# A change to a kernel

A Trainium2 kernel in raw Bass. Each change is traced through the code before it is run; then its result is given, and at the end why.

## The inputs

The reference program's inputs, by name, type and shape:

~~~text
x: float32 [1250, 512]
src: int32 [41250]
dst: int32 [41250]
edge_attr_512: float32 [41250, 512]
L0_gnn_virt_h: float32 [1, 512]
L0_gnn_virt_edge_index: int32 [2, 1]
L0_gnn_Wq: float32 [512, 512]
L0_gnn_Wk: float32 [512, 512]
L0_gnn_Wv: float32 [512, 512]
L0_gnn_bn_gamma: float32 [512]
L0_gnn_bn_beta: float32 [512]
L0_mix_w_qkv: float32 [512, 1536]
L0_mix_w_out: float32 [512, 512]
L0_mix_b_out: float32 [512]
L0_ffn_gate_w: float32 [8, 512]
L0_ffn_w1: float32 [8, 512, 128]
L0_ffn_b1: float32 [8, 128]
L0_ffn_w2: float32 [8, 128, 512]
L0_ffn_b2: float32 [8, 512]
L0_ffn_sw1: float32 [512, 512]
L0_ffn_sb1: float32 [512]
L0_ffn_sw2: float32 [512, 512]
L0_ffn_sb2: float32 [512]
L1_gnn_Wm: float32 [512, 512]
L1_gnn_bm: float32 [512]
L1_gnn_Wu: float32 [512, 1024]
L1_gnn_bu: float32 [512]
L1_gnn_gamma: float32 [512]
L1_gnn_beta: float32 [512]
L1_mix_qkv_w: float32 [1536, 512]
L1_mix_qkv_b: float32 [1536]
L1_mix_out_w: float32 [512, 512]
L1_mix_out_b: float32 [512]
L1_mix_ln_gamma: float32 [512]
L1_mix_ln_beta: float32 [512]
L1_ffn_attn_w: float32 [512, 1]
L1_ffn_attn_b: float32 [1]
L1_ffn_gate_w: float32 [512, 8]
L1_ffn_gate_b: float32 [8]
L1_ffn_w1: float32 [8, 512, 256]
L1_ffn_b1: float32 [8, 256]
L1_ffn_w2: float32 [8, 256, 512]
L1_ffn_b2: float32 [8, 512]
~~~

## The kernel

This version passes the check below. Parts that the changes do not touch are left out, as marked.

~~~python
import concourse.bass as bass
from concourse import mybir
from contextlib import ExitStack
import numpy as np
F32 = mybir.dt.float32
F32R = mybir.dt.float32r
BF16 = mybir.dt.bfloat16
FP16 = mybir.dt.float16
I32 = mybir.dt.int32
U32 = mybir.dt.uint32
U16 = mybir.dt.uint16
ALU = mybir.AluOpType
ACT = mybir.ActivationFunctionType
AX = mybir.AxisListType
ds = bass.ds
N = 1250
D = 512
# ... lines 18 to 20 left out
P = 125
NT = N // P
# ... lines 23 to 30 left out
EPS = 1e-5
class Kernel:
    def __init__(self, nc, ctx):
        self.nc, self.ctx = nc, ctx
        self.banks = ctx.enter_context(nc.psum_tensor("banks", [128, 8, 512], F32))
        self.sems = []
    def sem(self, name):
        self.sems.append(self.nc.alloc_semaphore(name=name))
        return self.sems[-1]
    def clear(self):
        self.nc.clear_and_free_semaphores(self.sems)
        self.nc.all_engine_barrier()
# ... lines 43 to 49 stand in the diff
        def sb(name, shape, dt):
            return ctx.enter_context(nc.sbuf_tensor(name, shape, dt))
# ... lines 52 to 67 left out
        oh_s = sb("oh_s", [128, GC, 3 * SW], BF16)
        oh_d = sb("oh_d", [128, GC, P + 1], F32R)
# ... lines 70 to 75 stand in the diff
        s_all = k.sem("s_all")
        s_tab = k.sem("s_tab")
# ... lines 78 to 80 left out
        s_oh = [k.sem(f"s_oh{c}") for c in range(GC)]
        s_use = [k.sem(f"s_use{c}") for c in range(GC)]
# ... lines 83 to 88 stand in the diff
        banks = k.banks
        block = ctx.enter_context(nc.Block())
        edge_h = edge_attr.rearrange("(c p) f -> c p f", p=EC)
        def visits(eng, t):
            v0 = eng.value_load(tab[0:1, 0, ds(t, 1)], min_val=0, max_val=NT * G)
            v1 = eng.value_load(tab[0:1, 1, ds(t, 1)], min_val=1, max_val=NT * G)
            return v0, v1
        @block.sync
        def _(sp):
            sp.dma_start(idx_i[:, 0, :], src).then_inc(s_idx, 16)
            sp.dma_start(idx_i[:, 1, :], dst).then_inc(s_idx, 16)
            sp.wait_ge(s_tab, 1)
            with sp.Fori(0, NT) as t:
                v0, v1 = visits(sp, t)
                shift = sp.value_load(tab[0:1, 2, ds(t, 1)], min_val=0, max_val=2 * NT * G)
                with sp.Fori(v0, v1) as v:
                    g = sp.snap(nc.s_assert_within(v + shift - NT * G, 0, G - 1))
                    for c in range(GC):
# ... lines 107 to 112 stand in the diff
                      allow_small_or_imprecise_dtypes=True)
            pool.iota(iota_t[:, :, :], [[P, NT], [1, P + 1]], base=0, channel_multiplier=0,
                      allow_small_or_imprecise_dtypes=True)
            pool.iota(tcol[:, 0, :, :], [[P, NT], [0, G]], base=0, channel_multiplier=0,
                      allow_small_or_imprecise_dtypes=True)
            pool.iota(tcol[:, 1, :, :], [[P, NT], [0, G]], base=P, channel_multiplier=0,
                      allow_small_or_imprecise_dtypes=True)
            pool.iota(gnum[:, 0, :, :], [[0, NT], [1, G]], base=1, channel_multiplier=0,
# ... lines 121 to 130 left out
            with pool.Fori(0, NT) as t:
                v0, v1 = visits(pool, t)
                with pool.Fori(v0, v1) as v:
                    for c in POOL_LO:
                        pool.wait_ge(s_hi[c], v + 1)
                        pool.wait_ge(s_use[c], v + 1)
                        pool.tensor_tensor(e_lo[:, c, :], raw[:, c, :], e_hi[:, c, :].bitcast(F32),
# ... lines 138 to 144 stand in the diff
            with act.Fori(0, NT) as t:
                v0, v1 = visits(act, t)
                with act.Fori(v0, v1) as v:
                    for c in range(GC):
                        act.wait_ge(s_raw[c], v * 16 + 16)
                        act.wait_ge(s_use[c], v + 1)
                        act.copy(e_hi[:, c, :], raw[:, c, :]).then_inc(s_hi[c], 1)
                act.wait_ge(s_fin, t + 1)
# ... lines 153 to 168 stand in the diff
            dve.tensor_reduce(gext[:, 0, :], dg, AX.X, ALU.max).then_inc(s_prep, 1)
            dve.tensor_reduce(gext[:, 1, :], dg, AX.X, ALU.min, negate=True).then_inc(s_prep, 1)
# ... lines 171 to 173 left out
            def link(ins):
                step[0] += 1
                ins.then_inc(s_prep, 1)
                dve.wait_ge(s_prep, step[0])
# ... lines 178 to 197 left out
            link(dve.tensor_scalar(tab[:, 2, :], lo, float(NT * G), None, ALU.add))
# ... lines 199 to 205 stand in the diff
                shift = dve.value_load(tab[0:1, 2, ds(t, 1)], min_val=0, max_val=2 * NT * G)
                with dve.Fori(v0, v1) as v:
                    g = dve.snap(nc.s_assert_within(v + shift - NT * G, 0, G - 1))
                    for c in range(GC):
                        chunk = ds(g * GC + c, 1)
                        dve.wait_ge(s_use[c], v + 1)
                        dve.tensor_scalar(oh_s[:, c, :], iota_s[:, :], src_f[:, chunk], None, ALU.is_equal)
                        tile_nodes = iota_t[:, ds(t, 1), :].rearrange("p a f -> p (a f)")
# ... lines 214 to 216 left out
                        if c not in POOL_LO:
# ... lines 218 to 227 stand in the diff
                pe.sem_inc(s_use[c], 1)
            pe.sem_inc(s_tr, 1)
            pe.wait_ge(s_tab, 1)
            with pe.Fori(0, NT) as t:
                v0, v1 = visits(pe, t)
                pe.wait_ge(s_ct, t + 1)
                pe.wait_ge(s_es, t + 1)
# ... lines 235 to 250 left out
                pe.matmul(banks[:P, 3, :], zero_b[:, 0:P], zero_b[:, :], start=False, stop=True).then_inc(s_fin, 1)
                pe.wait_ge(s_ct, t + 2)
                pe.wait_ge(s_tre, t + 1)
# ... lines 254 to 257 left out
class Weights:
    def __init__(self, k, sb, name, pieces, stages=2):
        self.pieces, self.stages = [], stages
        for dram, hi, lo in pieces:
            rows = min(max(1, STAGE // hi.shape[-1]), hi.shape[1])
            self.pieces += [((dram, r, rows), hi[:, r:r + rows], lo[:, r:r + rows])
                            for r in range(0, hi.shape[1], rows)] if len(hi.shape) == 3 else [((dram, 0, 0), hi, lo)]
        self.stage = sb(f"{name}_stage", [128, stages, STAGE], F32)
        self.s_in = [k.sem(f"s_{name}_w_in{b}") for b in range(stages)]
        self.s_hi = k.sem(f"s_{name}_w_hi")
        self.s_lo = k.sem(f"s_{name}_w_lo")
    def view(self, n):
        hi = self.pieces[n][1]
        rows, size = hi.shape[0], hi.free_size()
        flat = self.stage[:rows, n % self.stages, 0:size]
        return flat if len(hi.shape) == 2 else flat.rearrange("p (a b) -> p a b", b=hi.shape[-1])
    def load(self, sp, *chosen, first=0, last=None):
        for n, ((dram, r, rows), _, _) in list(enumerate(self.pieces))[first:last]:
# ... lines 276 to 282 left out
    def high(self, act):
        for n, (_, hi, _) in enumerate(self.pieces):
            act.wait_ge(self.s_in[n % self.stages], 16 * (n // self.stages + 1))
            act.copy(hi, self.view(n)).then_inc(self.s_hi, 1)
    def low(self, dve):
        for n, (_, hi, lo) in enumerate(self.pieces):
# ... lines 289 to 291 left out
        for n, (_, hi, lo) in enumerate(self.pieces):
# ... lines 293 to 296 left out
    def wait(self, pe, pieces=None):
# ... lines 298 to 306 left out
class Normed:
    def __init__(self, k, sb, name, x, mean, rstd, ident, bank, affine=None):
        self.k, self.x, self.mean, self.rstd, self.ident, self.bank = k, x, mean, rstd, ident, bank
        self.affine = affine
        self.xn = sb(f"{name}_xn", [P, 2, D], F32)
        self.hi = sb(f"{name}_hi", [128, KT, 2, P], F32R)
        self.lo = sb(f"{name}_lo", [128, KT, 2, P], F32R)
        self.s_xn = k.sem(f"s_{name}_xn")
        self.s_aff = k.sem(f"s_{name}_aff")
        self.s_xt = k.sem(f"s_{name}_xt")
        self.s_hi = k.sem(f"s_{name}_hi")
        self.s_lo = k.sem(f"s_{name}_lo")
        self.s_used = k.sem(f"s_{name}_used")
# ... lines 320 to 345 left out
    def high(self, act, i):
        for h in range(2):
            act.wait_ge(self.s_xt, 2 * i + h + 1)
            act.wait_ge(self.s_used, i + 1)
            act.copy(self.hi[:, :, h, :], self.psum(h)).then_inc(self.s_hi, 1)
# ... lines 351 to 362 left out
def chain(eng, sem, start=0):
    n = [start]
    def link(ins):
        n[0] += 1
# ... lines 367 to 411 stand in the diff
    with ExitStack() as ctx:
        def sb(name, shape, dt):
            return ctx.enter_context(nc.sbuf_tensor(name, shape, dt))
# ... lines 415 to 417 left out
        with ExitStack() as inner:
            def sbi(name, shape, dt):
                return inner.enter_context(nc.sbuf_tensor(name, shape, dt))
# ... lines 421 to 437 left out
            def _(sp):
                w.load(sp)
                late.load(sp)
            @block.gpsimd
            def _(pool):
                pool.memset(vs[:, :, :, DH:DH + 1], 1.0).then_inc(s_one, 1)
                late.split(pool)
# ... lines 445 to 481 left out
            def _(dve):
                dve.sem_inc(s_kl, 2)
                xt.rows(dve, 0)
                w.low(dve)
                xt.low(dve, 0)
                with dve.Fori(0, NP) as i:
                    xt.rows(dve, i + 1)
                    for a in range(4):
                        dve.wait_ge(s_kh, 4 * i + a + 1)
                        for e, (r0, r1) in enumerate(rows):
                            q0, q1 = rows[1 - e]
                            ins = dve.tensor_tensor(kst[q0:q1, 2 * a + e, kcols(i)], banks[r0:r1, 2 + a % 2, 0:2 * P],
                                                    kst[r0:r1, 2 * a + e, kcols(i)].bitcast(F32), ALU.subtract)
                        ins.then_inc(s_kl, 1)
                    xt.low(dve, i + 1)
# ... lines 497 to 507 left out
        on = sb("on", [P, 2, D // 2], F32)
# ... lines 509 to 522 left out
        block = ctx.enter_context(nc.Block())
        rows = ((0, 64), (64, 128))
# ... lines 525 to 591 left out
        def _(act):
# ... lines 593 to 598 left out
            def out(i, h):
# ... lines 600 to 602 left out
                act.copy(so[:, h % 2, :], banks[:DH + 1, 2 + h % 2, 0:2 * P]).then_inc(s_so, 1)
# ... lines 604 to 623 left out
        def _(dve):
# ... lines 625 to 634 left out
            def divide(i, q):
# ... lines 636 to 641 left out
                dve.reciprocal(zr[:, 1], zr[:, 0]).then_inc(s_n, 1)
# ... lines 643 to 687 left out
def batchnorm_phase(k, x, y, ones_n, gamma, beta):
    nc, banks = k.nc, k.banks
    with ExitStack() as ctx:
        def sb(name, shape, dt):
            return ctx.enter_context(nc.sbuf_tensor(name, shape, dt))
# ... lines 693 to 704 left out
        block = ctx.enter_context(nc.Block())
        def tile(a, t):
            return a[:, ds(t, 1), :].rearrange("p a f -> p (a f)")
        @block.sync
        def _(sp):
            sp.dma_start(row[:, 0, :], gamma.partition_broadcast(P)).then_inc(s_row, 16)
            sp.dma_start(row[:, 1, :], beta.partition_broadcast(P)).then_inc(s_row, 16)
        @block.tensor
        def _(pe):
            for t in range(NT):
                ins = pe.matmul(banks[:P, 0, :], ones_n[:P, :P], y[:, t, :], start=t == 0, stop=t == NT - 1)
            ins.then_inc(s_m, 1)
            pe.sem_inc(s_u, 2)
            for t in range(NT):
                pe.wait_ge(s_s, t + 1)
                pe.matmul(banks[:P, 1, :], ones_n[:P, :P], sq[:, t % 2, :], start=t == 0,
                          stop=t == NT - 1).then_inc(s_u, 1)
        @block.scalar
        def _(act):
            with act.Fori(0, NP) as i:
                for h in range(2):
                    act.wait_ge(s_d, 2 * i + h + 1)
                    act.wait_ge(s_u, 2 * i + h + 1)
                    act.activation(sq[:, h, :], tile(y, 2 * i + h), ACT.Square).then_inc(s_s, 1)
            act.wait_ge(s_c, 1)
            act.activation(inv[:, 1, :], inv[:, 0, :], ACT.Sqrt).then_inc(s_v, 1)
# ... lines 731 to 750 left out
        def _(pool):
            with pool.Fori(0, NP) as i:
                for h in range(2):
                    pool.wait_ge(s_o, 4 * i + 3 + h)
                    pool.tensor_tensor(tile(y, 2 * i + h), tile(y, 2 * i + h), tile(x, 2 * i + h),
                                       ALU.add).then_inc(s_p, 1)
def mix_phase(k, name, x, y, mean, rstd, ident, mask, head_cols, head_rows, wqkv, qkv_b, q_cols, wout, out_b, affine=None, base=None):
    nc, banks = k.nc, k.banks
    with ExitStack() as ctx:
        def sb(nm, shape, dt):
            return ctx.enter_context(nc.sbuf_tensor(f"{name}_{nm}", shape, dt))
        def sem(nm):
            return k.sem(f"s_{name}_{nm}")
# ... lines 764 to 768 left out
        rows = sb("rows", [P, 5, D], F32)
# ... lines 770 to 772 left out
        with ExitStack() as inner:
            def sbi(nm, shape, dt):
                return inner.enter_context(nc.sbuf_tensor(nm, shape, dt))
            wk = [sbi(f"{name}_wk{a}", [128, KT, D], F32R) for a in range(2)]
            wv = [sbi(f"{name}_wv{a}", [128, KT, D], F32R) for a in range(2)]
            wo = [sbi(f"{name}_wo{a}", [128, KT, D], F32R) for a in range(2)]
            wsrc = wqkv.rearrange("(c p) f -> p c f", p=128)
            w = Weights(k, sbi, f"{name}k", [
                (wsrc[:, :, D:2 * D], wk[0][:], wk[1][:]), (wsrc[:, :, 2 * D:3 * D], wv[0][:], wv[1][:])], stages=3)
            late = Weights(k, sbi, f"{name}l", [
                (wout.rearrange("(c p) f -> p c f", p=128), wo[0][:], wo[1][:]),
# ... lines 784 to 789 stand in the diff
            ones = sbi(f"{name}_ones", [P, 2], F32)
            kvm = sbi(f"{name}_kvm", [128, KT, 128], F32)
            ksm = sbi(f"{name}_ksm", [128, KT], F32)
            ks8f = sbi(f"{name}_ks8f", [128, KT, H], F32)
            hcol = sbi(f"{name}_hcol", [128, KT, H], F32)
            hrow = sbi(f"{name}_hrow", [H, KT, 128], F32)
            kvt = [sbi(f"{name}_kvt{a}", [128, KT, 128], F32R) for a in range(2)]
# ... lines 797 to 804 left out
            def _(sp):
                sp.dma_start(rows[:, 2, :], out_b.partition_broadcast(P)).then_inc(s_row, 16)
                sp.dma_start(hcol[:, :, :], head_cols).then_inc(s_row, 16)
                sp.dma_start(hrow[:, :, :], head_rows).then_inc(s_row, 16)
                if affine:
                    sp.dma_start(rows[:, 3, :], affine[0].partition_broadcast(P)).then_inc(s_row, 16)
                    sp.dma_start(rows[:, 4, :], affine[1].partition_broadcast(P)).then_inc(s_row, 16)
                if bias:
                    sp.dma_start(rows[:, 0, :], qkv_b[D:2 * D].partition_broadcast(P)).then_inc(s_row, 16)
                    sp.dma_start(rows[:, 1, :], qkv_b[2 * D:3 * D].partition_broadcast(P)).then_inc(s_row, 16)
                    sp.dma_start(bq[:, :], q_cols).then_inc(s_row, 16)
                w.load(sp)
                late.load(sp)
            nrow = 48 + (32 if affine else 0) + (48 if bias else 0)
            @block.gpsimd
            def _(pool):
                pool.memset(ones[:, :], 1.0).then_inc(s_one, 1)
                late.split(pool)
            @block.tensor
            def _(pe):
# ... lines 825 to 851 left out
                for j in range(KT):
# ... lines 853 to 855 left out
                    ins = product(pe, banks[:, 2 + j, :], kvt, wo, lambda a, b, c: (a[:, c, :], b[:, c, :]), [j])
# ... lines 857 to 862 stand in the diff
                    for h in range(2):
                        if bias:
                            act.wait_ge(s_kb, 2 * i + h + 1)
                            src = kf[:, h, :]
                        else:
                            act.wait_ge(s_kp, 2 * i + h + 1)
                            src = banks[:P, 2 + h, :]
                        act.activation(kx[:, h, 0, :], src, ACT.Exp)
                        act.activation(kx[:, h, 1, :], src, ACT.Relu).then_inc(s_ke, 1)
                    for h in range(2):
                        act.wait_ge(s_kf, 2 * i + h + 1)
                        act.copy(kh[:, h, :], kf[:, h, :]).then_inc(s_kh, 1)
                    for h in range(2):
# ... lines 876 to 879 left out
                        act.copy(vh[:, h, :], vf[:, h, :] if bias else banks[:P, 4 + h, :]).then_inc(s_vh, 1)
                    xt.high(act, i + 1)
                act.wait_ge(s_f, 3)
                act.copy(kvt[0][:, :, :], kvm[:, :, :]).then_inc(s_f, 1)
                for j in range(KT):
                    act.wait_ge(s_w, j + 1)
# ... lines 886 to 891 stand in the diff
                w.low(dve)
                xt.low(dve, 0)
                with dve.Fori(0, NP) as i:
# ... lines 895 to 955 left out
        block = ctx.enter_context(nc.Block())
        def tile(a, t):
            return a[:, ds(t, 1), :].rearrange("p a f -> p (a f)")
# ... lines 959 to 999 left out
        def _(act):
            def elu(i):
# ... lines 1002 to 1006 left out
                for f in range(KT):
                    act.wait_ge(s_qf, KT * i + f + 1)
                    act.copy(qp[0][:, f, :], qf[:, f, :]).then_inc(s_qh, 1)
# ... lines 1010 to 1012 left out
            with act.Fori(0, NP) as i:
                act.wait_ge(s_zr, i + 1)
                act.copy(zs[0][:, :], rz[:, 1, :]).then_inc(s_zh, 1)
                act.wait_ge(s_qz, i + 2)
                act.wait_ge(s_o, 2 * i + 1)
                act.copy(qs[0][:, :, :, :].rearrange("p c h n -> p c (h n)"), qz[:, :, :]).then_inc(s_sh, 1)
# ... lines 1019 to 1021 left out
        def _(dve):
# ... lines 1023 to 1043 left out
            with dve.Fori(0, NP) as i:
# ... lines 1045 to 1047 left out
                dve.reciprocal(rz[:, 1, :], rz[:, 0, :]).then_inc(s_zr, 1)
# ... lines 1049 to 1071 left out
        def _(pool):
            pool.sem_inc(s_y, 2)
            with pool.Fori(0, NP) as i:
                for h in range(2):
                    t = 2 * i + h
                    if once is not None:
                        pool.wait_ge(s_b, t + 1)
                    pool.wait_ge(s_t, t + 3)
                    pool.tensor_tensor(tile(y, t), tile(y, t), tmp[:, h, :], ALU.add).then_inc(s_y, 1)
def eps_of(name):
    return {"mix0": 1e-6, "mix1": 1e-8}[name]
def flat(a, t):
    return a[:, ds(t, 1), :].rearrange("p a f -> p (a f)")
def plain(a, b, c):
    return a[:, c, :], b[:, c, :]
def experts_phase(k, x, mean, rstd, ident, sel, gate_w, w1, sw1, w2, sw2, b1_cols, b2_rows):
    nc, banks = k.nc, k.banks
    EX, FT = 8, 12
    with ExitStack() as ctx:
        def sb(nm, shape, dt):
            return ctx.enter_context(nc.sbuf_tensor(f"moe_{nm}", shape, dt))
        def sem(nm):
            return k.sem(f"s_moe_{nm}")
# ... lines 1095 to 1105 left out
            (w1.rearrange("(c p) f -> p c f", p=128), v1[0][:], v1[1][:])])
        late = Weights(k, sb, "moel", [
# ... lines 1108 to 1113 stand in the diff
        iota8 = sb("iota8", [P, EX], F32)
        g1 = sb("g1", [P, 8, 2, EX], F32)
# ... lines 1116 to 1123 left out
        s_ct = sem("ct")
# ... lines 1125 to 1132 left out
        block = ctx.enter_context(nc.Block())
# ... lines 1134 to 1136 left out
        def _(sp):
            sp.dma_start(b1[:, :], b1_cols).then_inc(s_bl, 16)
            sp.dma_start(hp[0:EX, :, :].rearrange("p a b -> p (a b)"), sel[:, 0:4 * P]).then_inc(s_bl, 16)
            sp.dma_start(hr[0:EX, :, :].rearrange("p a b -> p (a b)"), sel[:, 4 * P:8 * P]).then_inc(s_bl, 16)
            sp.dma_start(g1[0:EX, 0:2, :, :].rearrange("p a b c -> p (a b c)")[:, 0:EX * 128 - 8 * P],
                         sel[:, 8 * P:EX * 128]).then_inc(s_bl, 16)
            w.load(sp)
            late.load(sp)
        @block.gpsimd
        def _(pool):
            pool.iota(iota8[:, :], [[1, EX]], base=0, channel_multiplier=0,
                      allow_small_or_imprecise_dtypes=True).then_inc(s_c0, 1)
            late.split(pool)
        @block.tensor
        def _(pe):
# ... lines 1152 to 1156 left out
            with pe.Fori(0, NP) as i:
# ... lines 1158 to 1163 left out
                for q, f in enumerate(order):
                    if q == 3:
# ... lines 1166 to 1169 left out
                        ins.then_inc(s_ct, 1)
# ... lines 1171 to 1184 left out
                for h in range(2):
# ... lines 1186 to 1191 left out
                        ins = product(pe, out, ht, v2, half_of(h), [f], first=False, last=q == FT - 1)
# ... lines 1193 to 1198 stand in the diff
            with act.Fori(0, NP) as i:
                act.wait_ge(s_gs, LINKS * i + 2)
                act.activation(g1[:, 1], g1[:, 0], ACT.Exp).then_inc(s_ge, 1)
                for q in range(FT + 1):
# ... lines 1203 to 1208 left out
                    if q:
# ... lines 1210 to 1214 left out
                        act.copy(ht[0][:, f, :, :].rearrange("p h n -> p (h n)"),
                                 (hp if f < EX else hr)[:, m % 2, :]).then_inc(s_hh, 1)
                xt.high(act, i + 1)
        @block.vector
# ... lines 1219 to 1224 stand in the diff
            dve.tensor_copy(flat_sel[:, 4 * P:8 * P], hr[0:EX, :, :].rearrange("p a b -> p (a b)")).then_inc(s_c0, 1)
# ... lines 1226 to 1233 left out
            with dve.Fori(0, NP) as i:
                xt.rows(dve, i + 1)
                n = [0]
                def link(ins):
                    n[0] += 1
                    ins.then_inc(s_gs, 1)
                    dve.wait_ge(s_gs, LINKS * i + n[0])
# ... lines 1241 to 1266 left out
                dve.wait_ge(s_ct, i + 1)
# ... lines 1268 to 1290 left out
def graph_phase(k, x, y, mean, rstd, ident, deg, counts_d, esum_d, wm, wu, bias_rows, gamma, beta):
    nc, banks = k.nc, k.banks
    with ExitStack() as ctx:
        def sb(nm, shape, dt):
            return ctx.enter_context(nc.sbuf_tensor(f"gn_{nm}", shape, dt))
        def sem(nm):
            return k.sem(f"s_gn_{nm}")
# ... lines 1298 to 1316 left out
        stats = sb("stats", [P, NT, nc.vector.BN_STATS_DIM], F32)
        mv = sb("mv", [P, NT, 2], F32)
# ... lines 1319 to 1324 left out
        s_ag = sem("ag")
# ... lines 1326 to 1335 left out
        s_ln, s_sq, s_f1, s_f2 = sem("ln"), sem("sq"), sem("f1"), sem("f2")
        block = ctx.enter_context(nc.Block())
# ... lines 1338 to 1340 left out
        def _(sp):
            def load(n):
                t = tile_of(sp, n)
                sp.wait_ge(s_cl, n + 1)
                sp.dma_start(cin[:, :, :], counts_d[ds(t, 1), :, :, :].rearrange("t p a d -> (t p) a d")).then_inc(s_in[0], 16)
                sp.wait_ge(s_e1, n + 1)
                sp.dma_start(ein[:, :], esum_d[ds(t, 1), :, :].rearrange("t p f -> (t p) f")).then_inc(s_in[1], 16)
# ... lines 1348 to 1360 left out
            for landed in s_in:
                sp.wait_ge(landed, (NT + 3) * 16)
        @block.gpsimd
        def _(pool):
            late.split(pool)
            pool.wait_ge(s_row, 32)
            with pool.Fori(0, NT) as t:
                pool.tensor_tensor(flat(y, t), flat(y, t), row[:, 1, :], ALU.add).then_inc(s_yb, 1)
        @block.tensor
        def _(pe):
            def sums(n, h):
# ... lines 1372 to 1377 left out
                ins.then_inc(s_ag, 1)
            pe.sem_inc(xt.s_used, 1)
            pe.sem_inc(s_ag, 1)
# ... lines 1381 to 1388 left out
            with pe.Fori(0, NP) as i:
                pe.wait_ge(s_ge, 2 * i + 1)
                for h in range(2):
# ... lines 1392 to 1396 left out
                    pe.transpose(banks[0:2, 6 + h, 0:P], ag[:, h, D:D + 2], ident[:P, :P]).then_inc(s_at, 1)
# ... lines 1398 to 1423 left out
        def _(act):
            def counts_high(n):
                act.wait_ge(s_in[0], n * 16 + 16)
                act.wait_ge(s_ag, n + 1)
                act.copy(cs[0][:, :, :], cin[:, :, :]).then_inc(s_ch, 1)
            act.sem_inc(s_ge, 1)
            for t in range(NT):
                act.wait_ge(s_xf, t + 1)
                act.copy(xa[0][:, t, :], xf[:, t % 2, :]).then_inc(s_xh, 1)
# ... lines 1433 to 1437 left out
            with act.Fori(0, NP) as i:
                act.wait_ge(s_mp, KT * i + 1)
                act.wait_ge(s_u, 2 * i + 1)
                for h in range(2):
                    act.wait_ge(s_at, 2 * i + h + 3)
                    act.copy(at[0][:, :, h, :], banks[:, 4 + h, 0:KT * P].rearrange("p (c n) -> p c n", n=P))
                    act.copy(gt[:, h, :], banks[0:2, 6 + h, 0:P]).then_inc(s_ah, 1)
                counts_high(2 * i + 3)
                for f in range(KT):
                    act.wait_ge(s_mp, KT * i + f + 2)
                    act.copy(mt[0][:, f, :, :].rearrange("p h n -> p (h n)"), banks[:, 6 + f % 2, 0:2 * P]).then_inc(s_mh, 1)
# ... lines 1449 to 1455 left out
            act.activation(lr[:, 1, :], lr[:, 0, :], ACT.Sqrt).then_inc(s_sq, 1)
        @block.vector
        def _(dve):
# ... lines 1459 to 1462 left out
            def average(n, h):
                t = tile_of(dve, n)
                dve.wait_ge(s_in[1], n * 16 + 16)
                dve.wait_ge(s_ag, n + 2)
# ... lines 1467 to 1470 left out
                dve.tensor_scalar(ag[:, h, 0:D], ag[:, h, 0:D], rd[:, 1, ds(t, 1)], None, ALU.mult).then_inc(s_e2, 1)
# ... lines 1472 to 1500 left out
            with dve.Fori(0, NP) as i:
# ... lines 1502 to 1520 left out
                for h in range(2):
# ... lines 1522 to 1524 left out
                    dve.tensor_tensor(flat(x, t), xf[:, h, :], og[:, h, :], ALU.add).then_inc(s_go, 1)
                xt.low(dve, i + 1)
                for h in range(2):
                    t = 2 * i + h
                    dve.wait_ge(s_go, t + 3)
                    dve.bn_stats(flat(stats, t), flat(x, t)).then_inc(s_bs, 1)
            dve.wait_ge(s_bs, NT)
            for t in range(NT):
                dve.bn_aggr(mv[:, t, :], stats[:, t, :]).then_inc(s_bs, 1)
            dve.wait_ge(s_bs, 2 * NT)
            dve.tensor_scalar(lr[:, 0, :], mv[:, :, 1], EPS, None, ALU.add).then_inc(s_ln, 1)
            dve.wait_ge(s_sq, 1)
            dve.reciprocal(lr[:, 2, :], lr[:, 1, :]).then_inc(s_ln, 1)
# ... lines 1538 to 1550 left out
def pooled_phase(k, x, mean, rstd, ident, attn_w, attn_b, gate_w, gate_b, w1, b1_cols, w2, b2):
    nc, banks = k.nc, k.banks
    EX, HT, TOP = 8, 2, 2
    with ExitStack() as ctx:
        def sb(nm, shape, dt):
            return ctx.enter_context(nc.sbuf_tensor(f"po_{nm}", shape, dt))
        def sem(nm):
            return k.sem(f"s_po_{nm}")
# ... lines 1559 to 1561 left out
        with ExitStack() as inner:
            def sbi(nm, shape, dt):
                return inner.enter_context(nc.sbuf_tensor(f"po_{nm}", shape, dt))
# ... lines 1565 to 1569 left out
            xw = sbi("xw", [P, 2, D], F32)
            sc = sbi("sc", [P, 2, NT], F32)
            top = sbi("top", [128, 2], F32)
            glob = sbi("glob", [128, 1], F32)
            tot = sbi("tot", [128, 1], F32)
            pl = sbi("pl", [128, KT], F32)
            r1 = sbi("r1", [1, 8, EX], F32)
# ... lines 1577 to 1582 stand in the diff
            @block.sync
            def _(sp):
                sp.dma_start(aw[:, :], attn_w.partition_broadcast(P)).then_inc(s_in, 16)
                sp.dma_start(ab[:, :], attn_b.partition_broadcast(P)).then_inc(s_in, 16)
                sp.dma_start(gw[:, :, :], gate_w.rearrange("(c p) e -> p c e", p=128)).then_inc(s_in, 16)
                sp.dma_start(gb[:, :], gate_b.partition_broadcast(1)).then_inc(s_in, 16)
            @block.gpsimd
            def _(pool):
                pool.memset(ones[:, :], 1.0)
                pool.iota(iota8[:, :], [[1, EX]], base=0, channel_multiplier=0,
                          allow_small_or_imprecise_dtypes=True).then_inc(s_c, 1)
                pool.wait_ge(s_s, 4)
# ... lines 1595 to 1600 stand in the diff
                        dve.tensor_scalar(xa[:, t, :], x[:, t, :], mean[:, t:t + 1], rstd[:, t:t + 1], ALU.subtract,
                                          ALU.mult).then_inc(s_x, 1)
                    if t >= 2:
                        dve.wait_ge(s_m, t - 1)
                        dve.tensor_reduce(sc[:, 0, t - 2:t - 1], xw[:, t % 2, :], AX.X, ALU.add).then_inc(s_w, 1)
                    if 1 <= t <= NT:
                        dve.wait_ge(s_x, t)
# ... lines 1608 to 1643 left out
                link(dve.reciprocal(r0[:, 7:8], r0[:, 6:7]))
                link(dve.tensor_scalar(gn[:, :], r0[:, 3:5], r0[:, 7:8], None, ALU.mult))
                dve.sem_inc(s_gb, 1)
                dve.wait_ge(s_gb, 2)
# ... lines 1648 to 1653 stand in the diff
                act.activation(r1[:, 2], r1[:, 1], ACT.Exp).then_inc(s_ge, 1)
            @block.tensor
# ... lines 1656 to 1701 left out
        block = ctx.enter_context(nc.Block())
        @block.sync
        def _(sp):
            e = [sp.value_load(chosen[0:1, j:j + 1], min_val=0, max_val=EX - 1) for j in range(TOP)]
            for j in range(TOP):
                sp.dma_start(b1[:, j * HT:(j + 1) * HT], b1_cols[ds(e[j], 1)].rearrange("a p f -> (a p) f"))\
                  .then_inc(s_b1, 16)
            w.load(sp, e)
            late.load(sp, e)
        @block.gpsimd
        def _(pool):
            late.split(pool)
# ... lines 1714 to 1739 left out
        def _(act):
# ... lines 1741 to 1744 left out
            with act.Fori(0, NP) as i:
                for f in range(FT):
# ... lines 1747 to 1751 left out
                    act.copy(ht[0][:, f, :, :].rearrange("p h n -> p (h n)"), hf[:, f % 2, :]).then_inc(s_hh, 1)
# ... lines 1753 to 1781 left out
def graph_transformer(nc, x_in, src, dst, edge_attr, ident_in, mask_in, head_cols, head_rows, sel_in, mean_in,
# ... lines 1783 to 1787 left out
    counts_d = nc.dram_tensor("edge_counts", [NT, P, NT, P], U16).ap()
    esum_d = nc.dram_tensor("edge_sums", [NT, P, D], F32).ap()
    with ExitStack() as ctx:
        k = Kernel(nc, ctx)
        ident = k.keep("ident", [128, 128], F32)
        mask = k.keep("mask", [128, 128], F32)
        ones_n = k.keep("ones_n", [128, 128], F32)
        mean = k.keep("mean", [P, NT], F32)
        rstd = k.keep("rstd", [P, NT], F32)
# ... lines 1797 to 1808 stand in the diff
                        sp.dma_start(ident[:, :], ident_in).then_inc(s_const, 16)
# ... lines 1810 to 1849 stand in the diff
                @block.sync
                def _(sp):
                    for t in range(NT):
                        sp.dma_start(out[t * P:(t + 1) * P, :], y[:, t, :]).then_inc(s_out, 16)
                    sp.wait_ge(s_out, NT * 16)
# ... lines 1855 to 1904 left out
~~~

## The check

Each version is built for the chip and then run in the instruction-level simulator with its race detector on. The run must end, and the outputs must be finite and agree with the reference within bounds. A version can fail by a data race, a semaphore race, a deadlock, NaN or inf, wrong values, a read of memory that it has not written, or a refusal by the build. The simulator fills memory that was never written with NaN and refuses most reads of bytes that still belong to an earlier tile.

## Change 1, to the kernel above

~~~diff
--- before.py
+++ after.py
@@ -43,7 +43,7 @@
         self.sems = []
     def keep(self, name, shape, dt):
         return self.ctx.enter_context(self.nc.sbuf_tensor(name, shape, dt))
-def edge_phase(k, src, dst, edge_attr, counts, esum, deg, ident):
+def edge_phase(k, src, dst, edge_attr, counts, counts_d, esum_d, deg, ident, x_in, x, stats):
     nc = k.nc
     ctx = ExitStack()
     with ctx:
@@ -70,6 +70,7 @@
         oh_db = sb("oh_db", [128, GC, P + 1], BF16)
         zero_b = sb("zero_b", [128, D], BF16)
         ct = sb("ct", [128, 3 * SW], F32)
+        es = sb("es", [P, 2, D], F32)
         s_idx = k.sem("s_idx")
         s_iota = k.sem("s_iota")
         s_prep = k.sem("s_prep")
@@ -83,6 +84,10 @@
         s_fin = k.sem("s_fin")
         s_ct = k.sem("s_ct")
         s_es = k.sem("s_es")
+        s_ste = k.sem("s_ste")
+        s_stc = k.sem("s_stc")
+        s_x = k.sem("s_x")
+        s_xu = k.sem("s_xu")
         s_deg = k.sem("s_deg")
         s_tr = k.sem("s_tr")
         s_tre = k.sem("s_tre")
@@ -107,6 +112,9 @@
                         sp.wait_ge(s_lo[c], v + 1)
                         sp.dma_start(raw[:, c, :], edge_h[ds(GC * g + c, 1), :, :].rearrange("a p f -> (a p) f"))\
                           .then_inc(s_raw[c], 16)
+            sp.wait_ge(s_stc, NT * 16)
+            sp.wait_ge(s_ste, NT * 16 + 32)
+            sp.wait_ge(s_x, NT * 16 + 16)
         @block.gpsimd
         def _(pool):
             pool.iota(iota_s[:, :], [[1, 3 * SW]], base=0, channel_multiplier=0,
@@ -138,7 +146,11 @@
                                            ALU.subtract).then_inc(s_lo[c], 1)
         @block.scalar
         def _(act):
-            act.sem_inc(s_deg, 1)
+            def rows_of(t):
+                act.dma_start(flat(x, t), x_in[ds(t * P, P), :]).then_inc(s_x, 16)
+            rows_of(0)
+            act.sem_inc(s_es, 1)
+            act.sem_inc(s_ste, 32)
             act.sem_inc(s_ct, 1)
             act.sem_inc(s_tre, 1)
             act.wait_ge(s_tab, 1)
@@ -153,16 +165,29 @@
                 act.wait_ge(s_tr, t + 1)
                 act.wait_ge(s_deg, t + 1)
                 act.copy(ct[:P, :].rearrange("p (b f) -> p b f", b=3), banks[:P, 0:3, 0:SW]).then_inc(s_ct, 1)
+                act.wait_ge(s_ste, t * 16 + 16)
+                slot = act.snap(nc.s_assert_within(t % 2, 0, 1))
+                act.copy(es[:, ds(slot, 1), :].rearrange("p a f -> p (a f)"), banks[:P, 3, :]).then_inc(s_es, 1)
                 act.wait_ge(s_tr, t + 2)
                 act.copy(counts[:, ds(t, 1), 0:8, :].rearrange("p t (b a) f -> p (t b) (a f)", b=2),
                                banks[:P, 4:6, 0:4 * P])
                 act.copy(counts[:, ds(t, 1), 8:NT, :].rearrange("p t a f -> p (t a f)"),
                                banks[:P, 6, 0:2 * P]).then_inc(s_tre, 1)
+                act.wait_ge(s_xu, t + 1)
+                rows_of(act.snap(nc.s_assert_within((t + 1) % NT, 0, NT - 1)))
+                act.wait_ge(s_es, t + 2)
+                act.dma_start(esum_d[ds(t, 1), :, :].rearrange("t p f -> (t p) f"),
+                              es[:, ds(slot, 1), :].rearrange("p a f -> p (a f)")).then_inc(s_ste, 16)
+                act.wait_ge(s_tre, t + 2)
+                act.dma_start(counts_d[ds(t, 1), :, :, :].rearrange("t p a d -> (t p) a d"),
+                              counts[:, ds(t, 1), :, :].rearrange("p t a d -> p (t a) d")).then_inc(s_stc, 16)
+            stats.root(act)
         @block.vector
         def _(dve):
             dve.wait_ge(s_idx, 32)
             dve.tensor_copy(src_f[:, :], idx_i[:, 0, :]).then_inc(s_prep, 1)
             dve.tensor_copy(dst_f[:, :], idx_i[:, 1, :]).then_inc(s_prep, 1)
+            dve.memset(ct[:, :], 0.0)
             dve.memset(zero_b[:, :], 0.0).then_inc(s_prep, 1)
             dve.wait_ge(s_prep, 3)
             dg = dst_f[:, :].rearrange("p (g c) -> p g c", c=GC)
@@ -199,7 +224,6 @@
             for c in range(GC):
                 if c not in POOL_LO:
                     dve.sem_inc(s_lo[c], 1)
-            dve.sem_inc(s_es, 1)
             dve.sem_inc(s_tab, 1)
             with dve.Fori(0, NT) as t:
                 v0, v1 = visits(dve, t)
@@ -218,10 +242,16 @@
                             dve.wait_ge(s_hi[c], v + 1)
                             dve.tensor_tensor(e_lo[:, c, :], raw[:, c, :], e_hi[:, c, :].bitcast(F32),
                                               ALU.subtract).then_inc(s_lo[c], 1)
-                dve.wait_ge(s_fin, t + 1)
-                dve.wait_ge(s_ct, t + 2)
-                dve.tensor_reduce(deg[:, ds(t, 1)], ct[:P, :], AX.X, ALU.add).then_inc(s_deg, 1)
-                dve.tensor_copy(esum[:, ds(t, 1), :].rearrange("p a f -> p (a f)"), banks[:P, 3, :]).then_inc(s_es, 1)
+                stats.tile(dve, t, s_x)
+                dve.wait_ge(stats.s_bn, t + 1)
+                dve.sem_inc(s_xu, 1)
+                before = dve.snap(nc.s_assert_within((t + NT - 1) % NT, 0, NT - 1))
+                dve.wait_ge(s_ct, t + 1)
+                dve.tensor_reduce(deg[:, ds(before, 1)], ct[:P, :], AX.X, ALU.add).then_inc(s_deg, 1)
+            dve.wait_ge(s_ct, NT + 1)
+            dve.wait_ge(s_deg, NT)
+            dve.tensor_reduce(deg[:, NT - 1:NT], ct[:P, :], AX.X, ALU.add)
+            stats.finish(dve)
         @block.tensor
         def _(pe):
             for c in range(GC):
@@ -367,45 +397,47 @@
         ins.then_inc(sem, 1)
         eng.wait_ge(sem, n[0])
     return link
-def statistics(k, name, x, mean, rstd, again=None):
-    nc = k.nc
-    with ExitStack() as ctx:
-        stats = ctx.enter_context(nc.sbuf_tensor(f"{name}_stats", [P, NT, nc.vector.BN_STATS_DIM], F32))
-        mv = ctx.enter_context(nc.sbuf_tensor(f"{name}_mv", [P, NT, 2], F32))
-        var = ctx.enter_context(nc.sbuf_tensor(f"{name}_var", [P, 2, NT], F32))
-        s_bn = k.sem(f"s_{name}_bn")
-        s_ag = k.sem(f"s_{name}_ag")
-        s_st = k.sem(f"s_{name}_st")
-        s_sq = k.sem(f"s_{name}_sq")
-        block = ctx.enter_context(nc.Block())
-        @block.vector
-        def _(dve):
-            with dve.Fori(0, NT) as t:
-                dve.bn_stats(stats[:, ds(t, 1), :].rearrange("p a f -> p (a f)"),
-                             x[:, ds(t, 1), :].rearrange("p a f -> p (a f)")).then_inc(s_bn, 1)
-            dve.wait_ge(s_bn, NT)
-            for t in range(NT):
-                dve.bn_aggr(mv[:, t, :], stats[:, t, :]).then_inc(s_ag, 1)
-            dve.wait_ge(s_ag, NT)
-            link = chain(dve, s_st)
-            link(dve.tensor_copy(mean[:, 0:NT], mv[:, :, 0]))
-            link(dve.tensor_scalar(var[:, 0, :], mv[:, :, 1], EPS, None, ALU.add))
-            dve.wait_ge(s_sq, 1)
-            link(dve.reciprocal(rstd[:, 0:NT], var[:, 1, :]))
-            if again is not None:
-                link(dve.tensor_tensor(var[:, 0, :], rstd[:, 0:NT], rstd[:, 0:NT], ALU.mult))
-                link(dve.tensor_tensor(var[:, 0, :], var[:, 0, :], mv[:, :, 1], ALU.mult))
-                link(dve.tensor_scalar(var[:, 0, :], var[:, 0, :], EPS, None, ALU.add))
-                dve.wait_ge(s_sq, 2)
-                link(dve.reciprocal(again[:, 0:NT], var[:, 1, :]))
-                link(dve.tensor_tensor(again[:, :], again[:, :], rstd[:, :], ALU.mult))
-        @block.scalar
-        def _(act):
-            act.wait_ge(s_st, 2)
-            act.activation(var[:, 1, :], var[:, 0, :], ACT.Sqrt).then_inc(s_sq, 1)
-            if again is not None:
-                act.wait_ge(s_st, 6)
-                act.activation(var[:, 1, :], var[:, 0, :], ACT.Sqrt).then_inc(s_sq, 1)
+class Stats:
+    def __init__(self, k, sb, name, x, mean, rstd, again=None):
+        self.x, self.mean, self.rstd, self.again = x, mean, rstd, again
+        self.stats = sb(f"{name}_stats", [P, NT, k.nc.vector.BN_STATS_DIM], F32)
+        self.mv = sb(f"{name}_mv", [P, NT, 2], F32)
+        self.var = sb(f"{name}_var", [P, 2, NT], F32)
+        self.s_bn = k.sem(f"s_{name}_bn")
+        self.s_ag = k.sem(f"s_{name}_ag")
+        self.s_st = k.sem(f"s_{name}_st")
+        self.s_sq = k.sem(f"s_{name}_sq")
+    def tile(self, dve, t, landed=None):
+        if landed is not None:
+            dve.wait_ge(landed, t * 16 + 16)
+        dve.bn_stats(flat(self.stats, t), flat(self.x, t)).then_inc(self.s_bn, 1)
+    def tiles(self, dve):
+        with dve.Fori(0, NT) as t:
+            self.tile(dve, t)
+    def finish(self, dve):
+        mean, rstd, again, mv, var = self.mean, self.rstd, self.again, self.mv, self.var
+        dve.wait_ge(self.s_bn, NT)
+        for t in range(NT):
+            dve.bn_aggr(mv[:, t, :], self.stats[:, t, :]).then_inc(self.s_ag, 1)
+        dve.wait_ge(self.s_ag, NT)
+        link = chain(dve, self.s_st)
+        link(dve.tensor_copy(mean[:, :], mv[:, :, 0]))
+        link(dve.tensor_scalar(var[:, 0, :], mv[:, :, 1], EPS, None, ALU.add))
+        dve.wait_ge(self.s_sq, 1)
+        link(dve.reciprocal(rstd[:, :], var[:, 1, :]))
+        if again is not None:
+            link(dve.tensor_tensor(var[:, 0, :], rstd[:, :], rstd[:, :], ALU.mult))
+            link(dve.tensor_tensor(var[:, 0, :], var[:, 0, :], mv[:, :, 1], ALU.mult))
+            link(dve.tensor_scalar(var[:, 0, :], var[:, 0, :], EPS, None, ALU.add))
+            dve.wait_ge(self.s_sq, 2)
+            link(dve.reciprocal(again[:, :], var[:, 1, :]))
+            link(dve.tensor_tensor(again[:, :], again[:, :], rstd[:, :], ALU.mult))
+    def root(self, act):
+        act.wait_ge(self.s_st, 2)
+        act.activation(self.var[:, 1, :], self.var[:, 0, :], ACT.Sqrt).then_inc(self.s_sq, 1)
+        if self.again is not None:
+            act.wait_ge(self.s_st, 6)
+            act.activation(self.var[:, 1, :], self.var[:, 0, :], ACT.Sqrt).then_inc(self.s_sq, 1)
 def attention_phase(k, x, y, mean, rstd, counts, ident, Wq, Wk, Wv):
     nc = k.nc
     banks = k.banks
@@ -784,6 +816,7 @@
                 (wsrc[:, :, 0:D], wq[0][:], wq[1][:])])
             xt = Normed(k, sbi, f"{name}k", x, mean, rstd, ident, 0, gb)
             kx = sbi(f"{name}_kx", [P, 2, 2, D], F32)
+            stats = Stats(k, sbi, f"{name}s", x, base[0], base[1], again=rstd) if base else None
             kf = sbi(f"{name}_kf", [P, 2, D], F32)
             kh, kl, vh, vl = (sbi(f"{name}_{nm}", [P, 2, D], F32R) for nm in ("kh", "kl", "vh", "vl"))
             vf = sbi(f"{name}_vf", [P, 2, D], F32) if bias else None
@@ -857,6 +890,8 @@
                     ins.then_inc(s_w, 1)
             @block.scalar
             def _(act):
+                if stats:
+                    stats.root(act)
                 w.high(act)
                 xt.high(act, 0)
                 with act.Fori(0, NP) as i:
@@ -886,6 +921,9 @@
                     act.copy(kvw[0][:, j, :], banks[:, 2 + j, :]).then_inc(s_wh, 1)
             @block.vector
             def _(dve):
+                if stats:
+                    stats.tiles(dve)
+                    stats.finish(dve)
                 dve.wait_ge(s_row, nrow)
                 dve.memset(banks[:, 6:8, :], 0.0).then_inc(s_one, 1)
                 xt.rows(dve, 0)
@@ -1108,6 +1146,7 @@
             (w2.rearrange("e p f -> p e f"), v2[0][:, 0:EX], v2[1][:, 0:EX]),
             (sw2.rearrange("(c p) f -> p c f", p=128), v2[0][:, EX:], v2[1][:, EX:])])
         xt = Normed(k, sb, "moex", x, mean, rstd, ident, 0)
+        stats = Stats(k, sb, "st1", x, mean, rstd)
         ht = [sb(f"ht{a}", [128, FT, 2, P], F32R) for a in range(2)]
         hr = sb("hr", [128, 2, 2 * P], F32)
         hp = sb("hp", [128, 2, 2 * P], F32)
@@ -1193,6 +1232,7 @@
                     ins.then_inc(s_o, 1)
         @block.scalar
         def _(act):
+            stats.root(act)
             w.high(act)
             xt.high(act, 0)
             act.wait_ge(s_bl, 64)
@@ -1219,6 +1259,8 @@
         def _(dve):
             dve.sem_inc(s_hl, 3)
             dve.sem_inc(s_y, 2)
+            stats.tiles(dve)
+            stats.finish(dve)
             dve.wait_ge(s_bl, 64)
             flat_sel = sel_r[:, :, :].rearrange("p e m -> p (e m)")
             dve.tensor_copy(flat_sel[:, 0:4 * P], hp[0:EX, :, :].rearrange("p a b -> p (a b)"))
@@ -1577,6 +1619,7 @@
             r0 = sbi("r0", [1, 8], F32)
             gn = sbi("gn", [1, TOP], F32)
             iota8 = sbi("iota8", [1, EX], F32)
+            stats = Stats(k, sbi, "st3", x, mean, rstd)
             s_in, s_c, s_x, s_m, s_w, s_s = sem("in"), sem("c"), sem("x"), sem("m"), sem("w"), sem("s")
             s_all, s_e, s_pl, s_gl, s_ge, s_gb = sem("all"), sem("e"), sem("pl"), sem("gl"), sem("ge"), sem("gb")
             block = inner.enter_context(nc.Block())
@@ -1595,6 +1638,8 @@
                 pool.partition_all_reduce(glob[:, :], top[:, 0:1], 128, bass.bass_isa.ReduceOp.max).then_inc(s_all, 1)
             @block.vector
             def _(dve):
+                stats.tiles(dve)
+                stats.finish(dve)
                 dve.wait_ge(s_in, 64)
                 for t in range(NT + 2):
                     if t < NT:
@@ -1648,6 +1693,7 @@
                 dve.tensor_copy(gcol[:, :], banks[:P, 3, 0:TOP])
             @block.scalar
             def _(act):
+                stats.root(act)
                 act.wait_ge(s_s, 5)
                 act.activation(sc[:, 1, :], sc[:, 0, :], ACT.Exp, bias=top[:P, 1:2]).then_inc(s_e, 1)
                 act.wait_ge(s_s, 10)
@@ -1797,12 +1843,14 @@
         again = k.keep("again", [P, NT], F32)
         deg = k.keep("deg", [P, NT], F32)
         s_const = k.sem("s_const")
-        s_x = k.sem("s_x")
-        s_store = k.sem("s_store")
-        with ExitStack() as outer:
-            counts = outer.enter_context(nc.sbuf_tensor("counts", [P, NT, NT, P], U16))
+        with ExitStack() as rows:
+            x = rows.enter_context(nc.sbuf_tensor("rows_x", [P, NT, D], F32))
+            y = rows.enter_context(nc.sbuf_tensor("rows_y", [P, NT, D], F32))
             with ExitStack() as inner:
-                esum = inner.enter_context(nc.sbuf_tensor("esum", [P, NT, D], F32))
+                def sb(name, shape, dt):
+                    return inner.enter_context(nc.sbuf_tensor(name, shape, dt))
+                counts = sb("counts", [P, NT, NT, P], U16)
+                stats = Stats(k, sb, "st0", x, mean, rstd)
                 with nc.Block() as block:
                     @block.sync
                     def _(sp):
@@ -1810,40 +1858,17 @@
                         sp.dma_start(mask[:, :], mask_in).then_inc(s_const, 16)
                         sp.dma_start(ones_n[:, :], mean_in).then_inc(s_const, 16)
                         sp.wait_ge(s_const, 48)
-                edge_phase(k, src, dst, edge_attr, counts, esum, deg, ident)
-                with nc.Block() as block:
-                    @block.sync
-                    def _(sp):
-                        for t in range(NT):
-                            sp.dma_start(counts_d[t], counts[:, t, :, :]).then_inc(s_store, 16)
-                            sp.dma_start(esum_d[t], esum[:, t, :]).then_inc(s_store, 16)
-                        sp.wait_ge(s_store, 2 * NT * 16)
-        with ExitStack() as rows:
-            x = rows.enter_context(nc.sbuf_tensor("rows_x", [P, NT, D], F32))
-            y = rows.enter_context(nc.sbuf_tensor("rows_y", [P, NT, D], F32))
-            with ExitStack() as inner:
-                counts = inner.enter_context(nc.sbuf_tensor("counts_back", [P, NT, NT, P], U16))
-                with nc.Block() as block:
-                    @block.sync
-                    def _(sp):
-                        for t in range(NT):
-                            sp.dma_start(x[:, t, :], x_in[t * P:(t + 1) * P, :]).then_inc(s_x, 16)
-                            sp.dma_start(counts[:, t, :, :], counts_d[t]).then_inc(s_x, 16)
-                        sp.wait_ge(s_x, 2 * NT * 16)
-                statistics(k, "st0", x, mean, rstd)
+                edge_phase(k, src, dst, edge_attr, counts, counts_d, esum_d, deg, ident, x_in, x, stats)
                 attention_phase(k, x, y, mean, rstd, counts, ident, wq, wk, wv)
             batchnorm_phase(k, x, y, ones_n, bn_gamma, bn_beta)
             k.clear()
             mix_phase(k, "mix0", x, y, mean, rstd, ident, mask, head_cols, head_rows, mix0_wqkv, None, None, mix0_wout, mix0_bout)
             x, y = y, x
-            statistics(k, "st1", x, mean, rstd)
             experts_phase(k, x, mean, rstd, ident, sel_in, f0_gate, f0_w1, f0_sw1, f0_w2, f0_sw2, f0_b1, f0_b2)
             k.clear()
-            statistics(k, "st2", x, mean, rstd, again)
             mix_phase(k, "mix1", x, y, mean, again, ident, mask, head_cols, head_rows, mix1_wqkv, mix1_b, mix1_bq, mix1_wout, mix1_bout,
                       affine=(mix1_gamma, mix1_beta), base=(mean, rstd))
             graph_phase(k, x, y, mean, rstd, ident, deg, counts_d, esum_d, gn_wm, gn_wu, gn_bias, gn_gamma, gn_beta)
-            statistics(k, "st3", y, mean, rstd)
             pooled_phase(k, y, mean, rstd, ident, f1_attn_w, f1_attn_b, f1_gate_w, f1_gate_b, f1_w1, f1_b1, f1_w2, f1_b2)
             s_out = k.sem("s_out")
             with nc.Block() as block:
~~~

### Trace

1. The diff, hunk by hunk.
   - Edge signature: gains `counts_d`, `esum_d`, `x_in`, `x`, `stats`.
   - Buffers: `es` [P, 2, D] F32 is added. Semaphores `s_ste`, `s_stc`, `s_x`, `s_xu` are added.
   - Sync: three final waits.
   - Scalar: loads of `x`, bank 3 copied to `es[t % 2]`, and stores of `es` and `counts[t]`. The head increment of `s_deg` goes; `s_es` +1 and `s_ste` +32 come.
   - Vector: `ct` memset, `s_es` seed removed, `bn_stats` per trip, `deg` reduced one trip late.
   - `statistics` becomes class `Stats`, split into `tile`, `finish` and `root`, and placed in mix1, experts and pooled.
   - Top level: `x` and `y` are allocated before the edge phase; `esum`, the store block and the reload block go.

2. Does the `x` stream order itself? `rows_of(0)` brings `s_x` to 16. Vector trip 0 waits for 16, runs `bn_stats`, waits `s_bn >= 1` and raises `s_xu` to 1. Scalar waits `s_xu >= 1` and issues row 1. Trip 5 waits for 96, and row 5 was issued only after row 4 was read. Trip 9 issues `(9 + 1) % 10 = 0`, rewriting tile 0 with the same data after `s_xu >= 10`. The total is 16 + 160 = 176, and sync waits `NT * 16 + 16` = 176. At most one load is in flight, so each threshold has one meaning.

3. Is `ct` initialised before the early read? Vector trip 0 waits `s_ct >= 1`, met by the seed, and reads `ct[:P]`. The new `dve.memset(ct[:, :], 0.0)` precedes the `zero_b` memset on the same in-order engine, and that one feeds `wait_ge(s_prep, 3)`. Column `before = 9` receives 0, a placeholder.

4. Does the late `deg` pair up? At scalar trip t, `s_deg >= t + 1` needs the vector reduce of trip t, which needs `s_ct >= t + 1`, that is copy t-1. Trip 0: seed 1. Trip 1: copy 0 made it 2, and the reduce writes `deg[0]`. Trip 9 writes `deg[8]`. After the loop `s_ct >= 11` covers copy 9, `s_deg >= 10` orders the two writes of column 9, and `deg[9]` gets its real value. The removed scalar seed of `s_deg` is thus accounted for.

5. Can the trips deadlock? Tensor at trip t needs `s_ct >= t + 1` and `s_es >= t + 1`, both from scalar trip t-1 or seeds. Scalar needs `s_fin`, then `s_deg >= t + 1`; vector gets there after its visits and row t, which scalar issued in trip t-1. Scalar's `s_es >= t + 2` and `s_tre >= t + 2` follow its own copies. No cycle appears.

6. Bank 3 has moved from vector to scalar. Scalar has waited `s_fin >= t + 1`, and tensor reuses the bank after `s_es >= t + 1`. A scalar read of fp32 PSUM is legal. The store of `es` waits for `s_es >= t + 2` = 1 + (t + 1), so the copy is complete.

7. What protects an `es` slot from being rewritten while its store reads it? The wait is `act.wait_ge(s_ste, t * 16 + 16)` with 32 seeded.
   - t = 0: 32 >= 16 passes.
   - t = 1: 32 >= 32 passes with store 0 possibly still in flight. Scalar then issues store 1 onto the same semaphore.
   - t = 2: the threshold is 48, so 16 increments are needed out of the 32 belonging to stores 0 and 1. The intent is "store 0 done", but part of store 0 plus part of store 1 also gives 16.
   - t = 9: the threshold is 160, seed 32 plus 128, wanting stores 0 to 7 while store 8 may be adding too.

8. Is store 0 otherwise known to be finished before store 1 is issued? Between them scalar waits on `s_raw`, `s_use`, `s_fin`, `s_tr`, `s_deg`, `s_ste >= 32`, `s_xu` and `s_es`. None is an increment of store 0. The Trainium skill's DMA page says completion is not FIFO per issuing engine, and that two DMAs in flight on one semaphore let the later one's early increments fill the earlier one's count; it asks for one semaphore per in-flight slot.

9. Could the row load close it? Row 2 is issued in trip 1 after store 0, on the same queue, and vector sees `s_x >= 48` before `s_deg` reaches 3. A strongly ordered increment lands after earlier writes of the same SDMA engine, and both transfers have 125 partitions, so k = 5 on the lowest engines. That weakens the hazard on silicon. It rests on engine placement, though, not on a semaphore count of store 0. An ordering check working from semaphores has no edge from store 0 to the `s_ste >= 48` wait that excludes store 1's increments.

10. The `counts` stores share `s_stc`, but the only wait is for the total 160. `s_ste` ends at 192 = 160 + 32, also a total. Both are unambiguous.

11. `Stats` in mix1: the formal `rstd` is `again`, and `base` is `(mean, rstd)`, so `Stats(..., base[0], base[1], again=rstd)` writes the old three tensors. `finish` ends each link with a wait before `xt.rows(dve, 0)` reads them. `root` waits `s_st >= 2`, then 6, and `finish` waits `s_sq` 1, then 2: no cycle, since vector needs `w.high` only afterwards. Experts and pooled have the same order.

12. Space: `Stats` costs 240 + 80 + 80 = 400 bytes per partition and `es` 4096. `x` and `y` add 40960 to the edge phase, where `esum` leaves 20480. The other edge buffers are left out, so no total can be formed. The removed reload of `counts` is sound because `counts` now stays resident through attention.

13. Weighing: values, initialisation and liveness trace clean. The one open place is the two-slot `es` store stream on the single semaphore `s_ste`, met first at t = 2. The wait for 48 can be met by increments of store 0 or store 1. The forecast is a semaphore race. The remaining doubt is whether same-queue stores count as ordered in the check.

Verdict before the run: it fails with a semaphore race (chance of passing: 30 in 100).

### Result

The version failed with a semaphore race.

~~~text
SemaphoreRace: Activation (I-7694) waits for semaphore $143 s_ste >= 48, which can be met by Activation (I-392) (incremented it to 48) and also by Activation (I-392) (incremented it to 64): on hardware the wait may pass after either.
~~~

## Trying a fix

Step 7, with step 8, found this: `s_ste >= 48` is the wait of trip 2, and 48 and 64 are the increments of stores 0 and 1, both in flight. The repair holds each store until the previous one has finished; both `es` slots stay.

~~~diff
--- before.py
+++ after.py
@@ -177,4 +177,5 @@
                 rows_of(act.snap(nc.s_assert_within((t + 1) % NT, 0, NT - 1)))
                 act.wait_ge(s_es, t + 2)
+                act.wait_ge(s_ste, t * 16 + 32)
                 act.dma_start(esum_d[ds(t, 1), :, :].rearrange("t p f -> (t p) f"),
                               es[:, ds(slot, 1), :].rearrange("p a f -> p (a f)")).then_inc(s_ste, 16)
~~~

Before store t the count must be 32 + 16t, the seed plus stores 0 to t-1, so one store at most is in flight. Trip 2's wait for 48 then counts store 0 alone, and store 1's increment is ordered after it. The total stays 192 and no buffer is added. The new wait needs only an issued store, so no cycle arises. What remains is a fault in a later phase, or in left-out lines, that this race hid. Chance of passing: 84 in 100.

The patched version passed the check.

The pass confirms that one wait before each store ends the race and brings no deadlock or second fault that the check finds; it was not run on a chip. The patch cures the fault. It gives up the overlap of store t-1 with store t, while copy t may still run beside store t-1. The older wait for `t * 16 + 16` is now already met on arrival, so it could go.

## Why change 1 failed

A wait for at least a count names one store only if each increment it does not count comes after it, or after those it counts. The message applies this rule, and the Trainium skill's DMA page asks for one semaphore per in-flight slot. Before the change `esum` kept a slice per tile, stored in a later block that waited only for the total.

Harm on a chip is unclear: step 9's chain may order store 0 there.

The trace in hindsight. Step 7 decided it and step 8 supplied the rule; both conclusions hold. Step 8's list of scalar waits between the stores omits `act.wait_ge(s_tre, t + 2)`, which does not wait for store 0 either.

The result settles step 13's doubt: issue on one queue, and the row-load chain of step 9, do not satisfy the checker. Step 12's 240 bytes assumed a value of `BN_STATS_DIM` that is not printed, and its space total stayed open because of left-out lines; the patched version passed, so the buffers fit.

To carry over. When several DMAs can be in flight on one semaphore, look at each wait short of the total for an increment that it does not count and that is ordered neither after the wait nor after the increments that it counts. Keeping one DMA in flight per semaphore, or giving each slot its own semaphore with one DMA in flight on it, removes such an increment; a wait for the total needs neither.
